# Moving the expert-weight staging buffers into main-loop tensors and deferring part of the setup arithmetic into the first pipeline steps

A Trainium2 kernel in raw Bass, reviewed for correctness before it was run.

## The reference

~~~python
import numpy as np
import jax
import jax.numpy as jnp
def _softmax(x, axis=-1):
    return jax.nn.softmax(x, axis=axis)
def _gelu(x):
    return jax.nn.gelu(x, approximate=True)
def _silu(x):
    return jax.nn.silu(x)
def _sigmoid(x):
    return jax.nn.sigmoid(x)
def _layernorm(x, axis=-1, eps=1e-05):
    m = jnp.mean(x, axis=axis, keepdims=True)
    v = jnp.var(x, axis=axis, keepdims=True)
    return (x - m) / jnp.sqrt(v + eps)
def _scatter_add(tgt, idx, src, axis=0):
    return tgt.at[idx].add(src)
def _segment_sum(src, seg, n):
    return jax.ops.segment_sum(src, seg, n)
kernel_name = 'mk_adaln_d1_jaxref_r4_c38039'
def setup_inputs(seed: int=0):
    np.random.seed(seed)
    _w = jnp.asarray
    def _L0_attn_setup():
        import jax, jax.numpy as jnp
        import numpy as np
        D_MODEL = 256
        N_HEADS = 16
        ORDER = 6
        P2 = 2 * ORDER - 1
        EPS_CLAMP = 1e-06
        EPS_DEN = 1e-07
        def _beta_np():
            j = np.arange(ORDER, dtype=np.float32)
            alpha = (j + 1.0) ** (-1.5)
            tail = np.flip(np.cumsum(np.flip(alpha)))
            beta = np.concatenate([np.zeros(1, np.float32), tail[1:].astype(np.float32), np.zeros(ORDER - 1, np.float32)])
            return beta / beta.sum()
        def _cheb(x):
            T = [jnp.ones_like(x), x]
            for _ in range(2, P2):
                T.append(2.0 * x * T[-1] - T[-2])
            return jnp.stack(T, axis=3)
        key = jax.random.key(seed)
        k1, k2, k3 = jax.random.split(key, 3)
        B, S, D = (2, 256, D_MODEL)
        x = jax.random.normal(k1, (B, S, D), dtype=jnp.float32)
        W_in = jax.random.normal(k2, (3 * D, D), dtype=jnp.float32) * 0.02
        W_out = jax.random.normal(k3, (D, D), dtype=jnp.float32) * 0.02
        return {'x': x, 'W_in': W_in, 'W_out': W_out}
    _L0_attn_in = _L0_attn_setup()
    def _L0_ffn_setup():
        import jax, jax.numpy as jnp
        import numpy as np
        E = 8
        K = 2
        key = jax.random.key(seed)
        ks = jax.random.split(key, 8)
        B, T, d = (4, 512, 256)
        h = 4 * d // E
        s = 0.02
        X = jax.random.normal(ks[0], (B, T, d), jnp.float32)
        routing_W = jax.random.normal(ks[1], (E, d), jnp.float32) * s
        expert_bias = jnp.zeros((E,), jnp.float32)
        sW1 = jax.random.normal(ks[2], (d, h), jnp.float32) * s
        sb1 = jnp.zeros((h,), jnp.float32)
        sW2 = jax.random.normal(ks[3], (h, d), jnp.float32) * s
        sb2 = jnp.zeros((d,), jnp.float32)
        rW1 = jax.random.normal(ks[4], (E, d, h), jnp.float32) * s
        rb1 = jnp.zeros((E, h), jnp.float32)
        rW2 = jax.random.normal(ks[5], (E, h, d), jnp.float32) * s
        rb2 = jnp.zeros((E, d), jnp.float32)
        return dict(X=X, routing_W=routing_W, expert_bias=expert_bias, sW1=sW1, sb1=sb1, sW2=sW2, sb2=sb2, rW1=rW1, rb1=rb1, rW2=rW2, rb2=rb2)
    _L0_ffn_in = _L0_ffn_setup()
    _L0_c = _w((lambda *s: np.random.randn(*s).astype(np.float32) * 0.05)(8, 256))
    _L0_wmod = _w((lambda *s: np.random.randn(*s).astype(np.float32) * 0.05)(256, 6 * 256) * 256 ** (-0.5))
    _d = {'L0_attn_x': _L0_attn_in['x'], 'L0_attn_W_in': _L0_attn_in['W_in'], 'L0_attn_W_out': _L0_attn_in['W_out'], 'L0_ffn_routing_W': _L0_ffn_in['routing_W'], 'L0_ffn_expert_bias': _L0_ffn_in['expert_bias'], 'L0_ffn_sW1': _L0_ffn_in['sW1'], 'L0_ffn_sb1': _L0_ffn_in['sb1'], 'L0_ffn_sW2': _L0_ffn_in['sW2'], 'L0_ffn_sb2': _L0_ffn_in['sb2'], 'L0_ffn_rW1': _L0_ffn_in['rW1'], 'L0_ffn_rb1': _L0_ffn_in['rb1'], 'L0_ffn_rW2': _L0_ffn_in['rW2'], 'L0_ffn_rb2': _L0_ffn_in['rb2'], 'L0_c': _L0_c, 'L0_wmod': _L0_wmod}
    _x0 = _d['L0_attn_x']
    _d['L0_attn_x'] = jax.random.normal(jax.random.fold_in(jax.random.key(seed), 1), (8, 1024, 256), dtype=_x0.dtype)
    del _x0
    return _d
def reference(L0_attn_x, L0_attn_W_in, L0_attn_W_out, L0_ffn_routing_W, L0_ffn_expert_bias, L0_ffn_sW1, L0_ffn_sb1, L0_ffn_sW2, L0_ffn_sb2, L0_ffn_rW1, L0_ffn_rb1, L0_ffn_rW2, L0_ffn_rb2, L0_c, L0_wmod):
    def _L0_attn_ref(x, W_in, W_out):
        import jax, jax.numpy as jnp
        import numpy as np
        D_MODEL = 256
        N_HEADS = 16
        ORDER = 6
        P2 = 2 * ORDER - 1
        EPS_CLAMP = 1e-06
        EPS_DEN = 1e-07
        def _beta_np():
            j = np.arange(ORDER, dtype=np.float32)
            alpha = (j + 1.0) ** (-1.5)
            tail = np.flip(np.cumsum(np.flip(alpha)))
            beta = np.concatenate([np.zeros(1, np.float32), tail[1:].astype(np.float32), np.zeros(ORDER - 1, np.float32)])
            return beta / beta.sum()
        def _cheb(x):
            T = [jnp.ones_like(x), x]
            for _ in range(2, P2):
                T.append(2.0 * x * T[-1] - T[-2])
            return jnp.stack(T, axis=3)
        B, S, D = x.shape
        H, Dh = (N_HEADS, D // N_HEADS)
        qkv = jnp.einsum('bsd,ed->bse', x, W_in)
        q, k, v = jnp.split(qkv, 3, axis=-1)
        q = q.reshape(B, S, H, Dh).transpose(0, 2, 1, 3)
        k = k.reshape(B, S, H, Dh).transpose(0, 2, 1, 3)
        v = v.reshape(B, S, H, Dh).transpose(0, 2, 1, 3)
        inv_sqrt_d = 1.0 / jnp.sqrt(jnp.float32(Dh))
        xq = jnp.clip(q * inv_sqrt_d, -1.0 + EPS_CLAMP, 1.0 - EPS_CLAMP)
        xk = jnp.clip(k * inv_sqrt_d, -1.0 + EPS_CLAMP, 1.0 - EPS_CLAMP)
        Tq = _cheb(xq)
        Tk = _cheb(xk)
        beta = jnp.asarray(_beta_np())
        Tv = Tk * v[:, :, :, None, :]
        kv_prefix = jnp.cumsum(Tv, axis=2)
        ks_prefix = jnp.cumsum(Tk.sum(axis=-1), axis=2)
        kv_beta = kv_prefix * beta[None, None, None, :, None]
        k_beta = ks_prefix * beta[None, None, None, :]
        num = (Tq * kv_beta).sum(axis=3)
        den = (Tq.sum(axis=-1) * k_beta).sum(axis=3)
        out_h = num / (den[..., None] + EPS_DEN)
        out = out_h.transpose(0, 2, 1, 3).reshape(B, S, H * Dh)
        return jnp.einsum('bsd,ed->bse', out, W_out)
    def _L0_ffn_ref(X, routing_W, expert_bias, sW1, sb1, sW2, sb2, rW1, rb1, rW2, rb2):
        import jax, jax.numpy as jnp
        import numpy as np
        E = 8
        K = 2
        B, T, d = X.shape
        shared = jax.nn.silu(X @ sW1 + sb1) @ sW2 + sb2
        logits = jnp.einsum('btd,ed->bte', X, routing_W) + expert_bias
        activation = jnp.sqrt(jax.nn.softplus(logits))
        top_vals, top_idx = jax.lax.top_k(activation, K)
        combine = jnp.sum(jax.nn.one_hot(top_idx, E, dtype=X.dtype) * top_vals[..., None], axis=-2)
        Xf = X.reshape(-1, d)
        cf = combine.reshape(-1, E)
        hdn = jax.nn.silu(jnp.einsum('nd,edh->enh', Xf, rW1) + rb1[:, None, :])
        y = jnp.einsum('enh,ehd->end', hdn, rW2) + rb2[:, None, :]
        routed = jnp.einsum('ne,end->nd', cf, y).reshape(B, T, d)
        return shared + routed
    x = L0_attn_x
    mod = (_silu(L0_c) @ L0_wmod).reshape(L0_c.shape[0], 6, 1, -1)
    sa, ca, ga, sb, cb, gb = (mod[:, 0], mod[:, 1], mod[:, 2], mod[:, 3], mod[:, 4], mod[:, 5])
    ga = (2 * (ga >= 0) - 1) * jnp.maximum(jnp.abs(ga), 0.25)
    gb = (2 * (gb >= 0) - 1) * jnp.maximum(jnp.abs(gb), 0.25)
    h = _layernorm(x, axis=-1) * (1 + ca) + sa
    x = x + ga * _L0_attn_ref(h, L0_attn_W_in, L0_attn_W_out)
    h = _layernorm(x, axis=-1) * (1 + cb) + sb
    x = x + gb * _L0_ffn_ref(h, L0_ffn_routing_W, L0_ffn_expert_bias, L0_ffn_sW1, L0_ffn_sb1, L0_ffn_sW2, L0_ffn_sb2, L0_ffn_rW1, L0_ffn_rb1, L0_ffn_rW2, L0_ffn_rb2)
    return x
_drawn_inputs = setup_inputs
def setup_inputs(seed=0):
    import zlib
    import numpy as np
    out = dict(_drawn_inputs(seed))
    spreads = {'L0_ffn_expert_bias': (0.0, 0.37),
     'L0_ffn_sb1': (0.0, 0.8),
     'L0_ffn_sb2': (0.0, 0.3),
     'L0_ffn_rb1': (0.0, 0.8),
     'L0_ffn_rb2': (0.0, 0.293)}
    factors = {'L0_attn_W_in': 8.0,
     'L0_attn_W_out': 8.0,
     'L0_ffn_sW1': 6.123,
     'L0_ffn_sW2': 5.803,
     'L0_ffn_rW1': 4.422,
     'L0_ffn_rW2': 4.147}
    for name, (base, spread) in spreads.items():
        noise = np.random.default_rng([zlib.crc32(name.encode()), seed]).standard_normal(out[name].shape)
        drawn = base * np.exp(spread * noise) if base else spread * noise
        out[name] = jnp.asarray(drawn.astype(out[name].dtype))
    for name, factor in factors.items():
        out[name] = (out[name] * factor).astype(out[name].dtype)
    return out
~~~

## The kernel before

This version passed the check below.

Parts that the change does not touch are left out, as marked.

~~~python
import concourse.bass as bass
from concourse import mybir
from contextlib import ExitStack
import numpy as np
B, S, D = 8, 1024, 256
P = 128
KD = D // P
H, DH = 16, 16
E = 8
NE = E + 1
HID = 4 * D // E
CT = 512
NT = CT // P
CB = S // CT
NC = B * CB
ORDER = 6
ND = ORDER - 1
CLIP = 1.0 - 1e-6
HPH = H // KD
QS = 32
SPL = 2 * (3 * E + 1)
LQ = 2 * QS
XS = 4
# ... lines 24 to 30 left out
GAMMA = chebyshev_weights()
# ... lines 32 to 37 left out
ROWS = head_rows()
CONSTS = {"ident": P, "headsum": 4 * QS, "densum": QS, "headsel": NT * KD * P, "kshift": 1, "rowmask": 2,
# ... lines 40 to 66 left out
def build(nc, x_d, w_in_d, w_out_d, rout_d, ebias_d, sw1_d, sb1_d, sw2_d, sb2_d,
          rw1_d, rb1_d, rw2_d, rb2_d, c_d, wmod_d, const_d, out_d):
    f32, f32r, bf16 = mybir.dt.float32, mybir.dt.float32r, mybir.dt.bfloat16
    ALU = mybir.AluOpType
    ACT = mybir.ActivationFunctionType
    AX = mybir.AxisListType
    EPS_LN, EPS_DEN = 1e-5, 1e-7
    ctx = ExitStack()
    with ctx:
        def sb(name, shape, dt=f32):
            return ctx.enter_context(nc.sbuf_tensor(name, shape, dt))
        def sem(name):
            return ctx.enter_context(nc.semaphore(name))
# ... lines 80 to 88 left out
        PC = ("-half", "half", "one", "eps", "1/D") + tuple(range(15, 0, -2))
# ... lines 90 to 101 left out
        gate_rows = nc.dram_tensor("gate_rows", [B, 2 * D], f32).ap()
# ... lines 103 to 115 left out
        NF = 18
# ... lines 117 to 135 left out
        NG = 3
# ... lines 137 to 139 left out
        used = [0]
        def tmp(n):
            v = flat[:, used[0]:used[0] + n]
            used[0] += n
            return v
        win_rows = tmp(6 * D).rearrange("p (m d) -> p m d", m=6)
        winT = tmp(KD * 3 * D).rearrange("p (k e) -> p k e", k=KD)
        wout_rows = tmp(2 * D).rearrange("p (m d) -> p m d", m=2)
        wmod = tmp(KD * 6 * D).rearrange("p (k n) -> p k n", k=KD)
        w1f = tmp(NE * KD * HID).rearrange("p (e k h) -> p e k h", e=NE, k=KD)
        cfself = tmp(E * P)
        c_rows = tmp(D)
        silu_c = tmp(D)
        scT = tmp(KD * B).rearrange("p (k b) -> p k b", k=KD)
        rt_rows = tmp(D)
        rtF = tmp(KD * QS).rearrange("p (k e) -> p k e", k=KD)
        b1_rows = tmp(HID)
        b1T = tmp(NE)
        eb = tmp(1)
        r2f, r2h, r2l = tmp(D), tmp(D), tmp(D)
        gsign, gneg, gabs, gfull = tmp(2 * D), tmp(2 * D), tmp(2 * D), tmp(2 * D)
        assert used[0] <= NF * KD * CT
        tr = [ctx.enter_context(nc.psum_tensor(f"tr{k}", [P, CT], f32)) for k in range(2)]
        ring = [ctx.enter_context(nc.psum_tensor(f"ring{k}", [P, CT], f32)) for k in range(2)]
        cfb = ctx.enter_context(nc.psum_tensor("cfb", [P, CT], f32))
        misc = ctx.enter_context(nc.psum_tensor("misc", [P, CT], f32))
        acc = [ctx.enter_context(nc.psum_tensor(f"acc{k}", [P, 2, D], f32)) for k in range(2)]
        x_loaded = [sem(f"x_loaded{p}") for p in range(CB)]
        stored = [sem(f"stored{p}") for p in range(CB)]
        stats_ready = [sem(f"stats{n}_ready") for n in range(2)]
        mv_steps = [sem(f"mean_var{n}_steps") for n in range(2)]
        rstd_ready = [sem(f"rstd{n}_ready") for n in range(2)]
# ... lines 172 to 195 left out
        log_parts = sem("logit_parts")
        exp_ready, inv2_ready = sem("exp_ready"), sem("inverse_of_2_plus_u")
        score_steps, rank_steps = sem("score_steps"), sem("rank_steps")
        split_steps = sem("split_steps")
        split_T, cf_ready = sem("combine_transposed"), sem("combine_rows")
        cfb_ready, hidw_ready = sem("combine_spread"), sem("hidden_weighted")
        expert_done = sem("expert_done")
        ffn_gated, fin_ready = sem("ffn_gated"), sem("output_ready")
        NSCORE, NRANK, NSPLIT, NMV = 19, 7, 7, 9
        b1_row = sem("expert_biases_of_row")
        gate_loaded = [sem("ga_loaded"), sem("gb_loaded")]
        x_v = x_d.rearrange("b (c t p) d -> b c p t d", c=CB, p=P)
        o_v = out_d.rearrange("b (c t p) d -> b c p t d", c=CB, p=P)
        ALL = dict(norm=True, qkv=True, attn=True, second=True, ffn=True)
        def some(*names):
            return {k: k in names for k in ALL}
        FIRST = [(0, 0, some("norm", "qkv", "attn")), (0, 1, some("norm", "qkv", "attn", "second"))]
        LAST = [(B - 1, 0, some("qkv", "attn", "second", "ffn")), (B - 1, 1, some("attn", "second", "ffn")),
                (B, 0, some("second", "ffn")), (B, 1, some("ffn"))]
        RING = ["e0", "e1", "e2", "k0", "k1", "q0", "q1", "e3", "e4", "e5", "v0", "v1", "e6", "e7", "e8"]
        USES = len(RING)
# ... lines 217 to 230 left out
        HALVES = ["k0", "k1", "q0", "q1", "v0", "v1"]
# ... lines 232 to 248 left out
        def inv_std(pool, n, i, p):
# ... lines 250 to 253 left out
            t = lambda k: ms[:, n, k]
            nc.gpsimd.tensor_tensor(t(0), m0, m1, ALU.add).then_inc(mv_steps[n], 1)
            nc.gpsimd.tensor_tensor(t(1), m0, m1, ALU.subtract).then_inc(mv_steps[n], 1)
            nc.gpsimd.tensor_tensor(t(2), s0, s1, ALU.add).then_inc(mv_steps[n], 1)
            pool.wait_ge(mv_steps[n], NMV * c + 3)
            nc.gpsimd.tensor_tensor(t(3), t(0), k_("half", NT), ALU.mult).then_inc(mv_steps[n], 1)
# ... lines 260 to 262 left out
            nc.gpsimd.tensor_tensor(t(6), t(4), t(4), ALU.mult).then_inc(mv_steps[n], 1)
            nc.gpsimd.tensor_tensor(t(7), t(5), k_("eps", NT), ALU.add).then_inc(mv_steps[n], 1)
            pool.wait_ge(mv_steps[n], NMV * c + 8)
            nc.gpsimd.tensor_tensor(t(8), t(6), t(7), ALU.add).then_inc(mv_steps[n], 1)
            pool.wait_ge(mv_steps[n], NMV * c + 9)
            nc.gpsimd.tensor_tensor(t(9), t(8), k_("-half", NT), ALU.pow).then_inc(rstd_ready[n], 1)
# ... lines 269 to 279 left out
        def normalise(dve, n, i, p):
# ... lines 281 to 287 left out
            last.then_inc(norm_ready[n], 1)
        def load(sp, i, p):
            ge(sp, x_loaded[p], 16 * i)
            sp.dma_start(xin_of(i, p), x_v[i, p]).then_inc(x_loaded[p], 16)
        in_win, in_wout, in_small, in_const, in_wmod, in_w1, in_w2, in_r2, in_gates = (
            sem(f"in_{n}") for n in ("win", "wout", "small", "const", "wmod", "w1", "w2", "r2", "gate_rows"))
# ... lines 294 to 299 left out
        with nc.Block() as block:
            @block.sync
            def _(sp):
                sp.dma_start(c_rows[0:B, :], c_d).then_inc(in_small, 16)
                sp.dma_start(rt_rows[0:E, :], rout_d).then_inc(in_small, 16)
                sp.dma_start(b1_rows[0:1, :], sb1_d.rearrange("(a h) -> a h", a=1)).then_inc(in_small, 16)
                sp.dma_start(b1_rows[1:NE, :], rb1_d).then_inc(in_small, 16)
                sp.dma_start(eb[0:E, :], ebias_d.rearrange("(e a) -> e a", a=1)).then_inc(in_small, 16)
                sp.dma_start(win_rows, w_in_d.rearrange("(m p) d -> p m d", p=P)).then_inc(in_win, 16)
                for p in range(CB):
                    load(sp, 0, p)
                sp.dma_start(wmod, wmod_d.rearrange("(k p) n -> p k n", p=P)).then_inc(in_wmod, 16)
                sp.dma_start(wout_rows, w_out_d.rearrange("(m p) d -> p m d", p=P)).then_inc(in_wout, 16)
                sp.dma_start(w1f[:, 0], sw1_d.rearrange("(k p) h -> p k h", p=P)).then_inc(in_w1, 16)
                sp.dma_start(w1f[:, 1:NE].rearrange("p e k h -> p (e k) h"),
                             rw1_d.rearrange("e (k p) h -> p (e k) h", p=P)).then_inc(in_w1, 16)
                sp.wait_ge(s_g2, 1)
                sp.dma_start(gate_rows, gfull[0:B, :]).then_inc(in_gates, 16)
                sp.wait_ge(in_gates, 16)
            @block.gpsimd
            def _(pool):
                for n, what in enumerate(PC):
                    value = {"-half": -0.5, "half": 0.5, "one": 1.0, "eps": EPS_LN, "1/D": 1.0 / D}.get(what) or 2.0 / what
                    nc.gpsimd.memset(pool_c[:, n:n + 1], value).then_inc(s_pow, 1)
                nc.gpsimd.memset(split[:, :, :], 1.0).then_inc(s_pow, 1)
                nc.gpsimd.memset(zero[:, :], 0.0).then_inc(s_pow, 1)
                nc.gpsimd.memset(logT[:, :], 0.0).then_inc(s_pow, 1)
                nc.gpsimd.memset(rtF, 0.0).then_inc(s_pow, 1)
                nc.gpsimd.memset(blog[:, :], 0.0).then_inc(s_pow, 1)
                pool.wait_ge(s_pow, len(PC) + 5)
                for p in range(CB):
                    inv_std(pool, 0, 0, p)
            @block.scalar
            def _(act):
                act.dma_start(const[:, :], const_d[:, 0:at]).then_inc(in_const, 16)
                act.dma_start(cfself, const_d[:, at:at + E * P]).then_inc(in_const, 16)
                act.dma_start(w2[:, 0], sw2_d).then_inc(in_w2, 16)
                act.dma_start(w2[:, 1:NE], rw2_d.rearrange("e h d -> h e d")).then_inc(in_w2, 16)
                for half in range(2):
                    r = half * (SPL // 2)
                    for copy in range(3):
                        act.dma_start(r2f[r + copy * E:r + (copy + 1) * E, :], rb2_d).then_inc(in_r2, 16)
                    act.dma_start(r2f[r + 3 * E:r + 3 * E + 1, :],
                                  sb2_d.rearrange("(a d) -> a d", a=1)).then_inc(in_r2, 16)
                act.wait_ge(in_small, 5 * 16)
                nc.scalar.activation(silu_c[0:B, :], c_rows[0:B, :], ACT.Silu).then_inc(s_silu, 1)
# ... lines 346 to 351 left out
                act.wait_ge(s_winT, 6)
                nc.scalar.activation(winH[:, :, :], winT, ACT.Copy).then_inc(s_hi, 1)
                for m in range(2):
                    act.wait_ge(s_tr, 8 + m)
                    for k in range(KD):
                        last = nc.scalar.activation(wo[:, k, m * P:(m + 1) * P], ring[m % 2][:, k * P:(k + 1) * P],
                                                    ACT.Copy)
                    last.then_inc(s_wo, 1)
                act.wait_ge(in_w1, 32)
                nc.scalar.activation(w1H[:, :, :, :], w1f, ACT.Copy).then_inc(s_hi, 1)
                act.wait_ge(s_wo, 2)
            @block.vector
            def _(dve):
                dve.wait_ge(s_tr, 1)
                nc.vector.tensor_copy(scT, tr[0][:, 0:KD * B].rearrange("p (k b) -> p k b", k=KD)).then_inc(s_scT, 1)
                dve.wait_ge(s_pow, len(PC) + 5)
                nc.vector.tensor_copy(rtF[:, :, 0:E], tr[0][:, 64:64 + KD * E].rearrange("p (k e) -> p k e", k=KD)).then_inc(s_rtT, 1)
                nc.vector.tensor_copy(b1T, tr[0][:, 128:128 + NE]).then_inc(s_b1T, 1)
                dve.wait_ge(s_rtT, 1)
                nc.vector.tensor_copy(rt[:, :, 0], rtF).then_inc(s_rtT, 1)
                dve.wait_ge(s_rtT, 2)
                nc.vector.tensor_tensor(rt[:, :, 1], rtF, rt[:, :, 0].bitcast(f32), ALU.subtract).then_inc(s_rtT, 1)
                token_stats(dve, 0, 0, 0)
                dve.wait_ge(s_modps, 1)
# ... lines 376 to 380 left out
                g = acc[0][0:B].rearrange("p g d -> p (g d)")
                nc.vector.tensor_scalar(gsign[0:B], g, 0.0, 2.0, ALU.is_ge, ALU.mult).then_inc(s_g1, 1)
                nc.vector.tensor_scalar(gneg[0:B], g, -1.0, 0.25, ALU.mult, ALU.max).then_inc(s_g1, 1)
                dve.wait_ge(s_g1, 2)
                nc.vector.tensor_tensor(gabs[0:B], g, gneg[0:B], ALU.max).then_inc(s_g1, 1)
                dve.wait_ge(s_g1, 3)
                nc.vector.scalar_tensor_tensor(out=gfull[0:B], in0=gsign[0:B], scalar=-1.0, in1=gabs[0:B],
                                               op0=ALU.add, op1=ALU.mult).then_inc(s_g2, 1)
                normalise(dve, 0, 0, 0)
                token_stats(dve, 0, 0, 1)
                dve.wait_ge(s_hi, 1)
                nc.vector.tensor_tensor(winL[:, :, :], winT, winH[:, :, :].bitcast(f32), ALU.subtract)
                dve.wait_ge(s_hi, 2)
                nc.vector.tensor_tensor(w1L[:, :, :, :], w1f, w1H[:, :, :, :].bitcast(f32), ALU.subtract)
                dve.wait_ge(s_bias, 1)
                nc.vector.tensor_copy(bqkv[:, :, :], misc[:, 128:128 + 6 * B].rearrange("p (m b) -> p m b", m=6))
                dve.wait_ge(s_b1T, 1)
                nc.vector.tensor_tensor(b1.rearrange("p b m -> p m b"), misc[:, 192:192 + NE * B].rearrange("p (m b) -> p m b", m=NE),
                                        b1T.unsqueeze(2).to_broadcast([P, NE, B]), ALU.add)
                nc.vector.tensor_scalar(blog[0:E, :], misc[0:E, 320:320 + B], eb[0:E, :], None, ALU.add)
                dve.wait_ge(in_r2, 8 * 16)
                nc.vector.tensor_copy(r2[:, :], r2f[0:SPL, :]).then_inc(s_r2, 1)
                dve.wait_ge(s_r2, 1)
                nc.vector.tensor_tensor(r2l[0:SPL, :], r2f[0:SPL, :], r2[:, :].bitcast(f32), ALU.subtract).then_inc(s_r2, 1)
                nc.vector.tensor_scalar(r2h[0:SPL, :], r2[:, :].bitcast(f32), cv["rowmask"][0:SPL, 0:1], None,
                                        ALU.mult).then_inc(s_r2, 1)
                dve.wait_ge(s_r2, 3)
                nc.vector.scalar_tensor_tensor(out=r2[:, :], in0=r2l[0:SPL, :], scalar=cv["rowmask"][0:SPL, 1:2],
                                               in1=r2h[0:SPL, :], op0=ALU.mult, op1=ALU.add).then_inc(s_r2, 1)
                nc.vector.tensor_copy(cfsel[:, :, :], cfself[0:SPL // 2, :].rearrange("p (e m) -> p e m", e=E)).then_inc(s_r2, 1)
                dve.wait_ge(s_r2, 5)
                dve.wait_ge(in_w2, 32)
            @block.tensor
            def _(pe):
                pe.wait_ge(in_const, 32)
                pe.wait_ge(in_small, 5 * 16)
                pe.wait_ge(s_silu, 1)
                for k in range(KD):
                    nc.tensor.transpose(tr[0][:, k * B:(k + 1) * B], silu_c[0:B, k * P:(k + 1) * P], ident[0:B, 0:B])
                    nc.tensor.transpose(tr[0][:, 64 + k * E:64 + (k + 1) * E], rt_rows[0:E, k * P:(k + 1) * P],
                                        ident[0:E, 0:E])
                nc.tensor.transpose(tr[0][:, 128:128 + NE], b1_rows[0:NE, :], ident[0:NE, 0:NE]).then_inc(s_tr, 1)
                pe.wait_ge(in_win, 16)
                for m in range(6):
# ... lines 425 to 447 left out
                for k in range(KD):
                    last = nc.tensor.matmul(acc[0][0:B], scT[:, k], gcols[:, k], start=(k == 0), stop=(k == KD - 1))
                last.then_inc(s_gps, 1)
                pe.wait_ge(s_mods, 1)
                pe.wait_ge(s_winT, 6)
                pe.wait_ge(in_w1, 32)
                pe.wait_ge(s_rtT, 1)
                for m in range(6):
                    for k in range(KD):
                        nc.tensor.matmul(misc[:, 128 + m * B:128 + (m + 1) * B], winT[:, k, m * P:(m + 1) * P],
                                         mods[:, 0, k], start=(k == 0), stop=(k == KD - 1))
                for e in range(NE):
                    for k in range(KD):
                        nc.tensor.matmul(misc[:, 192 + e * B:192 + (e + 1) * B], w1f[:, e, k], mods[:, 2, k],
                                         start=(k == 0), stop=(k == KD - 1))
                for k in range(KD):
                    last = nc.tensor.matmul(misc[0:E, 320:320 + B], rtF[:, k, 0:E], mods[:, 2, k],
                                            start=(k == 0), stop=(k == KD - 1))
                last.then_inc(s_bias, 1)
        block = ctx.enter_context(nc.Block())
        @block.sync
        def _(sp):
            def store(i, p):
                sp.wait_ge(fin_ready, 2 * number(i, p) + 2)
                sp.dma_start(o_v[i, p], fin[:, :, :]).then_inc(stored[p], 16)
            def load_gate(i, which):
                sp.dma_start(gates[:, which], gate_rows[i, which * D:(which + 1) * D].partition_broadcast(P)) \
                    .then_inc(gate_loaded[which], 16)
            def step(i, p, stores, loads):
                if p == 0:
                    if loads or i < B:
                        if not isinstance(i, int) or i:
                            sp.wait_ge(x1_ready, 2 * number(i, 0))
                        load_gate(i, 0)
                    if stores:
# ... lines 483 to 485 left out
                if loads:
                    sp.wait_ge(x1_ready, 2 * number(i, p) + 2)
                    load(sp, i + 2, p)
            for p in range(CB):
# ... lines 490 to 498 left out
            for p in range(CB):
                sp.wait_ge(stored[p], 16 * B)
        @block.gpsimd
        def _(pool):
            g = nc.gpsimd
            def add_orders(i, p):
                c = number(i, p)
                pool.wait_ge(products, ND * c + 2)
                g.tensor_tensor(f(W), f(W), f(W + 1), ALU.add).then_inc(added, 1)
                pool.wait_ge(products, ND * c + 4)
                g.tensor_tensor(f(W + 2), f(W + 2), f(W + 3), ALU.add).then_inc(added, 1)
                pool.wait_ge(added, 3 * c + 2)
                g.tensor_tensor(f(W), f(W), f(W + 2), ALU.add).then_inc(added, 1)
            def scores(i, p):
                c = number(i, p)
# ... lines 514 to 554 left out
            def add_residual(i, p):
                c = number(i, p)
                for h in range(2):
                    pool.wait_ge(ffn_gated, 2 * c + h + 1)
                    o = fin[:, 2 * h:2 * h + 2]
                    g.tensor_tensor(o, o, x1[:, p, 2 * h:2 * h + 2], ALU.add).then_inc(fin_ready, 1)
            def step(i, p, st):
                if st["second"]:
# ... lines 563 to 581 left out
        def _(act):
            a = nc.scalar
            def highs(n, i, p):
                c = number(i, p)
                for k in range(KD):
                    act.wait_ge(transposed[n], 2 * c + k + 1)
                    out = n1H[:, k] if n == 0 else n2H[:, p, k]
                    a.activation(out, tr[k][:, :], ACT.Copy,
                                 scale=col(mods[:, 2 * n + 1, k], i)).then_inc(high_ready[n], 1)
            def copy_qkv(i, p, use, half):
                at, bank = use[half]
# ... lines 593 to 596 left out
                a.activation(feat[:, (K0 + p, Q0 + p, V0)[m // 2], m % 2], ring[bank][:, :], ACT.Identity,
                             bias=col(bqkv[:, (2, 3, 0, 1, 4, 5)[m]], i)).then_inc(ring_copied, 1)
            def square(i, p, q, which):
                c = number(i, p)
# ... lines 601 to 607 left out
                else:
                    act.wait_ge(squares, 6 * c + 3 * q + 1)
                    a.activation(f((qa, qb)[which - 1]), f(s), ACT.Square,
                                 bias=cv["biases"][:, which - 1:which]).then_inc(squares, 1)
            def scale_even(i, p):
                c = number(i, p)
                act.wait_ge(squares, 6 * c + 6)
                act.wait_ge(odd_ready, 4 * c + 3)
                a.activation(f(QSQ), f(QSQ), ACT.Copy, scale=GAMMA[1], bias=-0.5 * GAMMA[1]).then_inc(even_scaled, 1)
                a.activation(f(QA), f(QA), ACT.Copy, scale=GAMMA[3], bias=-0.125 * GAMMA[3]).then_inc(even_scaled, 1)
            def row_biases(i, use):
                act.wait_ge(ring_copied, use["e0"][0])
                a.activation(b1row[:, :], b1[:, i] if isinstance(i, int) else b1[:, bass.ds(i, 1)].rearrange("p a e -> p (a e)"),
                             ACT.Copy).then_inc(b1_row, 1)
            def hidden(i, p, use, e):
                at, bank = use[f"e{e}"]
                act.wait_ge(ring_filled, at + 1)
                if e == 0 and p == 0:
                    act.wait_ge(b1_row, i + 1)
                a.activation(hid[:, e % NG], ring[bank][:, :], ACT.Silu,
                             bias=b1row[:, e:e + 1]).then_inc(ring_copied, 1)
            def copy_logits(i, p):
                c = number(i, p)
                act.wait_ge(logits_ready, c + 1)
                ge(act, log_tok, c)
                a.activation(logT[0:LQ, :], misc[0:LQ, :], ACT.Identity, bias=col(blog, i)).then_inc(logT_ready, 1)
            def exps(i, p):
                c = number(i, p)
# ... lines 636 to 638 left out
            def combine_rows(i, p):
                c = number(i, p)
                act.wait_ge(split_T, c + 1)
                a.activation(cfB[:, :], misc[0:SPL // 2, :], ACT.Copy).then_inc(cf_ready, 1)
                a.activation(cfR[:, :], misc[0:SPL, :], ACT.Copy).then_inc(cf_ready, 1)
            def step(i, p, st):
                use = ring_of(i, p, st)
                nxt, prev, exp = later(i, p, 1), later(i, p, -1), later(i, p, -2)
                qkv, attn_, second, ffn = st["qkv"], st["attn"], st["second"], st["ffn"]
                def silu(e):
                    if ffn:
                        hidden(*exp, use, e)
                def copy(half):
                    if qkv:
                        copy_qkv(*nxt, use, half)
                if ffn and exp[1] == 0:
                    row_biases(exp[0], use)
                silu(0)
                silu(1)
                if qkv:
                    highs(0, *nxt)
                silu(2)
                if attn_:
                    scale_even(i, p)
                for half in HALVES[:4]:
                    copy(half)
# ... lines 665 to 672 left out
                silu(5)
                copy("v0")
                copy("v1")
                for e in range(6, NE):
                    silu(e)
                if qkv:
                    for q in range(2):
                        for which in range(3):
                            square(*nxt, q, which)
                if second:
                    combine_rows(*prev)
            highs(0, 0, 0)
            for half in HALVES:
                copy_qkv(0, 0, CHUNK0, half)
            for q in range(2):
                for which in range(3):
                    square(0, 0, q, which)
            for i, p, st in FIRST:
                step(i, p, st)
            with act.Fori(1, B - 1) as i:
                for p in range(CB):
                    step(i, p, ALL)
            for i, p, st in LAST:
                step(i, p, st)
        @block.vector
        def _(dve):
            v = nc.vector
            def lows(n, i, p):
                c = number(i, p)
                for k in range(KD):
# ... lines 703 to 705 left out
                    v.scalar_tensor_tensor(out=out, in0=tr[k][:, :], scalar=col(mods[:, 2 * n + 1, k], i),
                                           in1=hi.bitcast(f32), op0=ALU.mult, op1=ALU.subtract).then_inc(low_ready[n], 1)
            def clip(i, p, use, q):
                dve.wait_ge(ring_copied, use[("k1", "q1")[q]][0] + 1)
                x = (K0, Q0)[q] + p
                v.tensor_scalar(f(x), f(x), CLIP, -CLIP, ALU.min, ALU.max).then_inc(clipped, 1)
            def odd(i, p, q):
# ... lines 713 to 717 left out
                v.scalar_tensor_tensor(out=f(t3), in0=f(s), scalar=-0.75, in1=f(x),
                                       op0=ALU.add, op1=ALU.mult).then_inc(odd_ready, 1)
                v.scalar_tensor_tensor(out=f(t5), in0=f(t5), scalar=-0.078125, in1=f(x),
                                       op0=ALU.add, op1=ALU.mult).then_inc(odd_ready, 1)
            ORDERS = (0, 1, 3, 2, 4)
            def weigh(i, p, j):
# ... lines 724 to 730 left out
                elif n == 1 or n == 3:
                    v.scalar_tensor_tensor(out=f(W + n), in0=f(KS if n == 1 else KA), scalar=-0.5 if n == 1 else -0.125,
                                           in1=val, op0=ALU.add, op1=ALU.mult).then_inc(weighted, 1)
                else:
                    dve.wait_ge(odd_ready, 4 * c + n // 2)
                    v.tensor_tensor(f(W + n), f(KT3 if n == 2 else KT5), val, ALU.mult).then_inc(weighted, 1)
            def prefix(i, p, j):
                c = number(i, p)
# ... lines 739 to 746 left out
            def carry_over(i, p):
                if p == 0:
                    dve.wait_ge(scanned, ND * number(i, p) + ND)
                    v.tensor_copy(carry[:, :, :], feat[:, W:W + ND, :, CT - 1]).then_inc(carried, 1)
            def order_product(i, p, n):
                c = number(i, p)
# ... lines 753 to 757 left out
                if n in (1, 3):
                    dve.wait_ge(even_scaled, 2 * c + (n + 1) // 2)
                    v.tensor_tensor(w, w, f(QSQ if n == 1 else QA), ALU.mult).then_inc(products, 1)
                else:
                    if n:
# ... lines 763 to 765 left out
            def den_products(i, p):
# ... lines 767 to 770 left out
                v.tensor_tensor_scan(prod[:, :], cv["kshift"].to_broadcast([P, CT]), tr[0][:, :],
                                     kcarry[:, :] if p else 0.0, ALU.add, ALU.add).then_inc(ksum_ready, 1)
                dve.wait_ge(summed, 2 * c + 2)
                dve.wait_ge(ksum_ready, c + 1)
                if p == 0:
                    v.tensor_copy(kcarry[:, :], prod[:, CT - 1:CT]).then_inc(kcarried, 1)
                    dve.wait_ge(kcarried, i + 1)
                v.tensor_tensor(prod[:, :], tr[1][:, :], prod[:, :], ALU.mult).then_inc(prod_ready, 1)
            def invert(i, p):
                c = number(i, p)
                dve.wait_ge(den_ready, c + 1)
                v.tensor_scalar(denom[:, 0], misc[:, 0:P], EPS_DEN, None, ALU.add).then_inc(den_eps, 1)
                dve.wait_ge(den_eps, c + 1)
                v.reciprocal(denom[:, 1], denom[:, 0]).then_inc(den_inv, 1)
            def finish_numerator(i, p):
                dve.wait_ge(added, 3 * number(i, p) + 3)
                dve.wait_ge(products, ND * number(i, p) + ND)
                v.tensor_tensor(f(W), f(W), f(W + 4), ALU.add).then_inc(numerator, 1)
            def divide(i, p):
                c = number(i, p)
# ... lines 791 to 794 left out
            def residual(i, p):
# ... lines 796 to 802 left out
                for h in range(2):
                    dve.wait_ge(gated_ready, 2 * c + h + 1)
                    v.tensor_tensor(x1[:, p, 2 * h:2 * h + 2], gated[:, h], xin_of(i, p)[:, 2 * h:2 * h + 2],
                                    ALU.add).then_inc(x1_ready, 1)
            def logit_parts(i, p):
                c = number(i, p)
                dve.wait_ge(log_tok, c + 1)
                ge(dve, score_steps, NSCORE * c)
                terms = misc.rearrange("p (t q e) -> p t e q", t=NT, q=P // QS)[:, :, 0:E, 0:LQ // QS]
                v.tensor_reduce(route[:, L_].rearrange("p (t e) -> p t e", t=NT), terms, AX.X, ALU.add).then_inc(log_parts, 1)
                dve.wait_ge(log_parts, 3 * c + 1)
                v.scalar_tensor_tensor(out=route[:, NEG], in0=route[:, L_], scalar=-1.0, in1=route[:, L_],
                                       op0=ALU.mult, op1=ALU.min).then_inc(log_parts, 1)
                v.tensor_scalar(route[:, MX], route[:, L_], 0.0, None, ALU.max).then_inc(log_parts, 1)
            def inverse2(i, p):
                c = number(i, p)
                dve.wait_ge(exp_ready, c + 1)
                v.tensor_scalar(route[:, DN], route[:, U], 2.0, None, ALU.add).then_inc(inv2_ready, 1)
                dve.wait_ge(inv2_ready, 2 * c + 1)
                v.reciprocal(route[:, RC], route[:, DN]).then_inc(inv2_ready, 1)
            def choose(i, p):
# ... lines 824 to 836 left out
                dve.wait_ge(rank_steps, at + 4)
                v.tensor_tensor(pair[:, 0], pair[:, 0], pair[:, 1], ALU.add).then_inc(rank_steps, 1)
                dve.wait_ge(rank_steps, at + 5)
                v.tensor_reduce(rank[:, :], pair[:, 0].rearrange("p t e j -> p (t e) j"), AX.X,
                                ALU.add).then_inc(rank_steps, 1)
                dve.wait_ge(rank_steps, at + 6)
                ge(dve, split_steps, NSPLIT * c)
                v.scalar_tensor_tensor(out=route[:, CF], in0=rank[:, :], scalar=2.0, in1=route[:, AC],
                                       op0=ALU.is_lt, op1=ALU.mult).then_inc(rank_steps, 1)
            def weigh_hidden(i, p, use, e):
                c = number(i, p)
                dve.wait_ge(ring_copied, use[f"e{e}"][0] + 1)
                dve.wait_ge(cfb_ready, E * c + e)
                v.tensor_tensor(hid[:, e % NG], hid[:, e % NG], cfb[:, :], ALU.mult).then_inc(hidw_ready, 1)
            def output(i, p):
                c = number(i, p)
                dve.wait_ge(expert_done, NE * c + NE)
                dve.wait_ge(gate_loaded[1], 16 * (i + 1))
                ge(dve, stored[1 - p], 16 * (i + p))
                for h in range(2):
                    v.tensor_tensor(fin[:, 2 * h:2 * h + 2], acc[h][:, :, :], gate(1), ALU.mult).then_inc(ffn_gated, 1)
            def step(i, p, st):
                use = ring_of(i, p, st)
# ... lines 860 to 920 left out
                expert(8)
                if attn_:
                    finish_numerator(i, p)
                    divide(i, p)
                if ffn:
                    output(*exp)
                if qkv:
                    odd(*nxt, 0)
                    odd(*nxt, 1)
            lows(0, 0, 0)
            normalise(dve, 0, 0, 1)
            for q in range(2):
                clip(0, 0, CHUNK0, q)
            for q in range(2):
                odd(0, 0, q)
            for i, p, st in FIRST:
                step(i, p, st)
            for p in range(CB):
                step(1, p, ALL)
            with dve.Fori(2, B - 1) as i:
                for p in range(CB):
                    step(i, p, ALL)
            for i, p, st in LAST:
                step(i, p, st)
        @block.tensor
        def _(pe):
            mm = nc.tensor.matmul
# ... lines 948 to 1045 left out
            def expert_up(i, p, use, e):
                at, bank = use[f"e{e}"]
                pe.wait_ge(ring_copied, at - 1)
                split_product(ring[bank][:, :], halves(w1H[:, e]), halves(w1L[:, e]),
                              halves(n2H[:, p]), halves(n2L[:, p])).then_inc(ring_filled, 1)
            def spread_weights(i, p, e):
                mm(cfb[:, :], cfsel[:, e - 1], cfB[:, :], start=True, stop=True).then_inc(cfb_ready, 1)
            def second_biases(i, p):
                c = number(i, p)
# ... lines 1055 to 1059 left out
            def expert_down(i, p, use, e):
                c = number(i, p)
                if e == 0:
                    pe.wait_ge(ring_copied, use["e0"][0] + 1)
                else:
                    pe.wait_ge(hidw_ready, E * c + e)
# ... lines 1066 to 1071 left out
            def step(i, p, st):
# ... lines 1073 to 1077 left out
                        if e + 2 < NE:
                            expert_up(*exp, use, e + 2)
                        expert_down(*exp, use, e)
                if ffn:
                    expert_up(*exp, use, 0)
                    expert_up(*exp, use, 1)
                    second_biases(*exp)
                if qkv:
                    transposes(0, *nxt)
                expert(0)
                if qkv:
                    for half in HALVES[:4]:
                        project(*nxt, use, half)
                expert(1)
                if second:
                    transposes(1, *prev, behind_norm=qkv)
                expert(2)
                if second:
                    route_logits(*prev)
# ... lines 1097 to 1110 left out
                if attn_:
                    spread_inverse(i, p)
                expert(6)
                expert(7)
                expert(8)
                if attn_:
                    project_out(i, p)
                if second:
                    combine_by_expert(*prev, attn_)
            transposes(0, 0, 0)
            for half in HALVES:
                project(0, 0, CHUNK0, half)
            for i, p, st in FIRST:
                step(i, p, st)
            for p in range(CB):
                step(1, p, ALL)
            with pe.Fori(2, B - 1) as i:
                for p in range(CB):
                    step(i, p, ALL)
            for i, p, st in LAST:
                step(i, p, st)
_INS = ['L0_attn_x', 'L0_attn_W_in', 'L0_attn_W_out', 'L0_ffn_routing_W', 'L0_ffn_expert_bias', 'L0_ffn_sW1',
        'L0_ffn_sb1', 'L0_ffn_sW2', 'L0_ffn_sb2', 'L0_ffn_rW1', 'L0_ffn_rb1', 'L0_ffn_rW2', 'L0_ffn_rb2', 'L0_c',
        'L0_wmod']
def kernel(**inputs):
# ... lines 1136 to 1139 left out
    for name in _INS:
        a = np.ascontiguousarray(inputs[name])
        arrays[f"in_{name}"] = a
        args.append(nc.dram_tensor(f"in_{name}", a.shape, mybir.dt.from_np(a.dtype), kind="ExternalInput").ap())
    a = constants()
    arrays["in_constants"] = a
    args.append(nc.dram_tensor("in_constants", a.shape, mybir.dt.float32, kind="ExternalInput").ap())
    args.append(nc.dram_tensor("out", (B, S, D), mybir.dt.float32, kind="ExternalOutput").ap())
# ... lines 1148 to 1151 left out
~~~

## The change

The setup block did work that the first attention steps do not need: the low halves of the expert weights, the second-layer bias split, the expert and router bias products. The change stages these inputs in `hid`, `x1` and `fin`, which the pipeline first writes later, and runs the arithmetic inside the main block. The bias products go through the idle `cfb` bank in step (0, 0). Three new semaphores hand the results over, and the per-row bias copy `row_biases` moves from the start of a step to the end of the preceding one.

~~~diff
--- before.py
+++ after.py
@@ -145,21 +145,27 @@
         win_rows = tmp(6 * D).rearrange("p (m d) -> p m d", m=6)
         winT = tmp(KD * 3 * D).rearrange("p (k e) -> p k e", k=KD)
         wout_rows = tmp(2 * D).rearrange("p (m d) -> p m d", m=2)
         wmod = tmp(KD * 6 * D).rearrange("p (k n) -> p k n", k=KD)
-        w1f = tmp(NE * KD * HID).rearrange("p (e k h) -> p e k h", e=NE, k=KD)
-        cfself = tmp(E * P)
         c_rows = tmp(D)
         silu_c = tmp(D)
         scT = tmp(KD * B).rearrange("p (k b) -> p k b", k=KD)
         rt_rows = tmp(D)
-        rtF = tmp(KD * QS).rearrange("p (k e) -> p k e", k=KD)
-        b1_rows = tmp(HID)
-        b1T = tmp(NE)
-        eb = tmp(1)
-        r2f, r2h, r2l = tmp(D), tmp(D), tmp(D)
         gsign, gneg, gabs, gfull = tmp(2 * D), tmp(2 * D), tmp(2 * D), tmp(2 * D)
         assert used[0] <= NF * KD * CT
+        late, at_late = hid.rearrange("p g t -> p (g t)"), [0]
+        def tmp_late(n):
+            v = late[:, at_late[0]:at_late[0] + n]
+            at_late[0] += n
+            return v
+        w1f = [tmp_late(KD * HID).rearrange("p (k h) -> p k h", k=KD)] \
+            + [x1[:, e // (E // 2), e % (E // 2)].rearrange("p (k h) -> p k h", k=KD) for e in range(E)]
+        w1f_routed = x1.rearrange("p s t (k h) -> p (s t) k h", k=KD)
+        cfself = fin.rearrange("p t d -> p (t d)")
+        b1_rows, b1T, eb = tmp_late(HID), tmp_late(NE), tmp_late(1)
+        rtF = tmp_late(KD * QS).rearrange("p (k e) -> p k e", k=KD)
+        r2f, r2h, r2l = tmp_late(D), tmp_late(D), tmp_late(D)
+        assert at_late[0] <= NG * CT and NT * D == KD * HID * (E // 2) and E * P == NT * D
         tr = [ctx.enter_context(nc.psum_tensor(f"tr{k}", [P, CT], f32)) for k in range(2)]
         ring = [ctx.enter_context(nc.psum_tensor(f"ring{k}", [P, CT], f32)) for k in range(2)]
         cfb = ctx.enter_context(nc.psum_tensor("cfb", [P, CT], f32))
         misc = ctx.enter_context(nc.psum_tensor("misc", [P, CT], f32))
@@ -201,8 +207,9 @@
         cfb_ready, hidw_ready = sem("combine_spread"), sem("hidden_weighted")
         expert_done = sem("expert_done")
         ffn_gated, fin_ready = sem("ffn_gated"), sem("output_ready")
         NSCORE, NRANK, NSPLIT, NMV = 19, 7, 7, 9
+        late_products, late_biases, late_weights = (sem(f"late_{n}") for n in ("bias_products", "biases", "weights"))
         b1_row = sem("expert_biases_of_row")
         gate_loaded = [sem("ga_loaded"), sem("gb_loaded")]
         x_v = x_d.rearrange("b (c t p) d -> b c p t d", c=CB, p=P)
         o_v = out_d.rearrange("b (c t p) d -> b c p t d", c=CB, p=P)
@@ -309,10 +316,10 @@
                 for p in range(CB):
                     load(sp, 0, p)
                 sp.dma_start(wmod, wmod_d.rearrange("(k p) n -> p k n", p=P)).then_inc(in_wmod, 16)
                 sp.dma_start(wout_rows, w_out_d.rearrange("(m p) d -> p m d", p=P)).then_inc(in_wout, 16)
-                sp.dma_start(w1f[:, 0], sw1_d.rearrange("(k p) h -> p k h", p=P)).then_inc(in_w1, 16)
-                sp.dma_start(w1f[:, 1:NE].rearrange("p e k h -> p (e k) h"),
+                sp.dma_start(w1f[0], sw1_d.rearrange("(k p) h -> p k h", p=P)).then_inc(in_w1, 16)
+                sp.dma_start(w1f_routed.rearrange("p e k h -> p (e k) h"),
                              rw1_d.rearrange("e (k p) h -> p (e k) h", p=P)).then_inc(in_w1, 16)
                 sp.wait_ge(s_g2, 1)
                 sp.dma_start(gate_rows, gfull[0:B, :]).then_inc(in_gates, 16)
                 sp.wait_ge(in_gates, 16)
@@ -357,9 +364,10 @@
                         last = nc.scalar.activation(wo[:, k, m * P:(m + 1) * P], ring[m % 2][:, k * P:(k + 1) * P],
                                                     ACT.Copy)
                     last.then_inc(s_wo, 1)
                 act.wait_ge(in_w1, 32)
-                nc.scalar.activation(w1H[:, :, :, :], w1f, ACT.Copy).then_inc(s_hi, 1)
+                nc.scalar.activation(w1H[:, 0], w1f[0], ACT.Copy)
+                nc.scalar.activation(w1H[:, 1:NE], w1f_routed, ACT.Copy).then_inc(s_hi, 1)
                 act.wait_ge(s_wo, 2)
             @block.vector
             def _(dve):
                 dve.wait_ge(s_tr, 1)
@@ -389,28 +397,10 @@
                 normalise(dve, 0, 0, 0)
                 token_stats(dve, 0, 0, 1)
                 dve.wait_ge(s_hi, 1)
                 nc.vector.tensor_tensor(winL[:, :, :], winT, winH[:, :, :].bitcast(f32), ALU.subtract)
-                dve.wait_ge(s_hi, 2)
-                nc.vector.tensor_tensor(w1L[:, :, :, :], w1f, w1H[:, :, :, :].bitcast(f32), ALU.subtract)
                 dve.wait_ge(s_bias, 1)
                 nc.vector.tensor_copy(bqkv[:, :, :], misc[:, 128:128 + 6 * B].rearrange("p (m b) -> p m b", m=6))
-                dve.wait_ge(s_b1T, 1)
-                nc.vector.tensor_tensor(b1.rearrange("p b m -> p m b"), misc[:, 192:192 + NE * B].rearrange("p (m b) -> p m b", m=NE),
-                                        b1T.unsqueeze(2).to_broadcast([P, NE, B]), ALU.add)
-                nc.vector.tensor_scalar(blog[0:E, :], misc[0:E, 320:320 + B], eb[0:E, :], None, ALU.add)
-                dve.wait_ge(in_r2, 8 * 16)
-                nc.vector.tensor_copy(r2[:, :], r2f[0:SPL, :]).then_inc(s_r2, 1)
-                dve.wait_ge(s_r2, 1)
-                nc.vector.tensor_tensor(r2l[0:SPL, :], r2f[0:SPL, :], r2[:, :].bitcast(f32), ALU.subtract).then_inc(s_r2, 1)
-                nc.vector.tensor_scalar(r2h[0:SPL, :], r2[:, :].bitcast(f32), cv["rowmask"][0:SPL, 0:1], None,
-                                        ALU.mult).then_inc(s_r2, 1)
-                dve.wait_ge(s_r2, 3)
-                nc.vector.scalar_tensor_tensor(out=r2[:, :], in0=r2l[0:SPL, :], scalar=cv["rowmask"][0:SPL, 1:2],
-                                               in1=r2h[0:SPL, :], op0=ALU.mult, op1=ALU.add).then_inc(s_r2, 1)
-                nc.vector.tensor_copy(cfsel[:, :, :], cfself[0:SPL // 2, :].rearrange("p (e m) -> p e m", e=E)).then_inc(s_r2, 1)
-                dve.wait_ge(s_r2, 5)
-                dve.wait_ge(in_w2, 32)
             @block.tensor
             def _(pe):
                 pe.wait_ge(in_const, 32)
                 pe.wait_ge(in_small, 5 * 16)
@@ -453,17 +443,10 @@
                 pe.wait_ge(in_w1, 32)
                 pe.wait_ge(s_rtT, 1)
                 for m in range(6):
                     for k in range(KD):
-                        nc.tensor.matmul(misc[:, 128 + m * B:128 + (m + 1) * B], winT[:, k, m * P:(m + 1) * P],
+                        last = nc.tensor.matmul(misc[:, 128 + m * B:128 + (m + 1) * B], winT[:, k, m * P:(m + 1) * P],
                                          mods[:, 0, k], start=(k == 0), stop=(k == KD - 1))
-                for e in range(NE):
-                    for k in range(KD):
-                        nc.tensor.matmul(misc[:, 192 + e * B:192 + (e + 1) * B], w1f[:, e, k], mods[:, 2, k],
-                                         start=(k == 0), stop=(k == KD - 1))
-                for k in range(KD):
-                    last = nc.tensor.matmul(misc[0:E, 320:320 + B], rtF[:, k, 0:E], mods[:, 2, k],
-                                            start=(k == 0), stop=(k == KD - 1))
                 last.then_inc(s_bias, 1)
         block = ctx.enter_context(nc.Block())
         @block.sync
         def _(sp):
@@ -615,9 +598,10 @@
                 act.wait_ge(odd_ready, 4 * c + 3)
                 a.activation(f(QSQ), f(QSQ), ACT.Copy, scale=GAMMA[1], bias=-0.5 * GAMMA[1]).then_inc(even_scaled, 1)
                 a.activation(f(QA), f(QA), ACT.Copy, scale=GAMMA[3], bias=-0.125 * GAMMA[3]).then_inc(even_scaled, 1)
             def row_biases(i, use):
-                act.wait_ge(ring_copied, use["e0"][0])
+                if use:
+                    act.wait_ge(ring_copied, use["e8"][0] + 1)
                 a.activation(b1row[:, :], b1[:, i] if isinstance(i, int) else b1[:, bass.ds(i, 1)].rearrange("p a e -> p (a e)"),
                              ACT.Copy).then_inc(b1_row, 1)
             def hidden(i, p, use, e):
                 at, bank = use[f"e{e}"]
@@ -650,10 +634,8 @@
                         hidden(*exp, use, e)
                 def copy(half):
                     if qkv:
                         copy_qkv(*nxt, use, half)
-                if ffn and exp[1] == 0:
-                    row_biases(exp[0], use)
                 silu(0)
                 silu(1)
                 if qkv:
                     highs(0, *nxt)
@@ -678,8 +660,10 @@
                 if qkv:
                     for q in range(2):
                         for which in range(3):
                             square(*nxt, q, which)
+                if p == 1 and (not isinstance(i, int) or i < B):
+                    row_biases(i, use if ffn else None)
                 if second:
                     combine_rows(*prev)
             highs(0, 0, 0)
             for half in HALVES:
@@ -687,8 +671,10 @@
             for q in range(2):
                 for which in range(3):
                     square(0, 0, q, which)
             for i, p, st in FIRST:
+                if number(i, p) == 1:
+                    act.wait_ge(late_biases, 2)
                 step(i, p, st)
             with act.Fori(1, B - 1) as i:
                 for p in range(CB):
                     step(i, p, ALL)
@@ -926,16 +912,40 @@
                     output(*exp)
                 if qkv:
                     odd(*nxt, 0)
                     odd(*nxt, 1)
+            def low_weights():
+                nc.vector.tensor_tensor(w1L[:, 0], w1f[0], w1H[:, 0].bitcast(f32), ALU.subtract).then_inc(late_weights, 1)
+                nc.vector.tensor_tensor(w1L[:, 1:NE], w1f_routed, w1H[:, 1:NE].bitcast(f32),
+                                        ALU.subtract).then_inc(late_weights, 1)
+                dve.wait_ge(in_r2, 8 * 16)
+                nc.vector.tensor_copy(r2[:, :], r2f[0:SPL, :]).then_inc(s_r2, 1)
+                dve.wait_ge(s_r2, 1)
+                nc.vector.tensor_tensor(r2l[0:SPL, :], r2f[0:SPL, :], r2[:, :].bitcast(f32), ALU.subtract).then_inc(s_r2, 1)
+                nc.vector.tensor_scalar(r2h[0:SPL, :], r2[:, :].bitcast(f32), cv["rowmask"][0:SPL, 0:1], None,
+                                        ALU.mult).then_inc(s_r2, 1)
+                dve.wait_ge(s_r2, 3)
+                nc.vector.scalar_tensor_tensor(out=r2[:, :], in0=r2l[0:SPL, :], scalar=cv["rowmask"][0:SPL, 1:2],
+                                               in1=r2h[0:SPL, :], op0=ALU.mult, op1=ALU.add).then_inc(s_r2, 1)
+                nc.vector.tensor_copy(cfsel[:, :, :], cfself[0:SPL // 2, :].rearrange("p (e m) -> p e m", e=E)).then_inc(late_weights, 1)
+            def biases_out():
+                dve.wait_ge(late_products, 1)
+                v.tensor_tensor(b1.rearrange("p b m -> p m b"), cfb[:, 0:NE * B].rearrange("p (m b) -> p m b", m=NE),
+                                b1T.unsqueeze(2).to_broadcast([P, NE, B]), ALU.add).then_inc(late_biases, 1)
+                v.tensor_scalar(blog[0:E, :], cfb[0:E, 128:128 + B], eb[0:E, :], None, ALU.add).then_inc(late_biases, 1)
             lows(0, 0, 0)
             normalise(dve, 0, 0, 1)
+            low_weights()
             for q in range(2):
                 clip(0, 0, CHUNK0, q)
             for q in range(2):
                 odd(0, 0, q)
             for i, p, st in FIRST:
                 step(i, p, st)
+                if number(i, p) == 0:
+                    biases_out()
+                    dve.wait_ge(late_biases, 2)
+                    dve.wait_ge(late_weights, 3)
             for p in range(CB):
                 step(1, p, ALL)
             with dve.Fori(2, B - 1) as i:
                 for p in range(CB):
@@ -1083,8 +1093,10 @@
                     expert_up(*exp, use, 1)
                     second_biases(*exp)
                 if qkv:
                     transposes(0, *nxt)
+                if isinstance(i, int) and number(i, p) == 0:
+                    bias_products()
                 expert(0)
                 if qkv:
                     for half in HALVES[:4]:
                         project(*nxt, use, half)
@@ -1116,13 +1128,23 @@
                 if attn_:
                     project_out(i, p)
                 if second:
                     combine_by_expert(*prev, attn_)
+            def bias_products():
+                for e in range(NE):
+                    for k in range(KD):
+                        mm(cfb[:, e * B:(e + 1) * B], w1f[e][:, k], mods[:, 2, k], start=(k == 0), stop=(k == KD - 1))
+                for k in range(KD):
+                    last = mm(cfb[0:E, 128:128 + B], rtF[:, k, 0:E], mods[:, 2, k], start=(k == 0), stop=(k == KD - 1))
+                last.then_inc(late_products, 1)
             transposes(0, 0, 0)
             for half in HALVES:
                 project(0, 0, CHUNK0, half)
             for i, p, st in FIRST:
                 step(i, p, st)
+            pe.wait_ge(late_weights, 3)
+            pe.wait_ge(s_r2, 4)
+            pe.wait_ge(in_w2, 32)
             for p in range(CB):
                 step(1, p, ALL)
             with pe.Fori(2, B - 1) as i:
                 for p in range(CB):
~~~

## The check

The check is the build for the chip, then a run in the instruction-level simulator with its race detector on. The run must end, and the outputs must be finite and agree with the reference within bounds. The ways it can end:

A. it passes
B. a data race: two accesses to the same memory (SBUF, PSUM or DRAM) that nothing orders, a PSUM bank conflict among them
C. a semaphore race: a wait that different increments can meet, or an increment or clear that is not ordered with a wait and can change what the wait sees
D. deadlock or hang: instructions wait on each other for ever, whether the build finds the cycle, the simulator stops, or the run times out
E. NaN or inf turns up in an output or on the way
F. wrong values: finite, but they differ from the reference by more than the check allows
G. a read of memory that was never written or still holds another tile's data, or an access out of bounds
H. the build refuses the kernel: no space, an operand or instruction that the hardware rules do not allow, or a check of the builder such as low-precision accumulation
I. the chip stops the program with an error

## The review, before the run

**Space and shapes.** `hid` offers NG·CT = 1536 columns. The late pieces take 256 + 128 + 9 + 1 + 64 + 768 = 1226. `x1` holds 8 × 256 columns, one KD·HID block per routed expert, and `w1f_routed` views the same bytes in the same order. `cfself` is 1024 columns, exactly `fin`. The visible uses of `hid`, `x1` and `fin` point to plain fp32.

**`x1` (routed weights).** Readers are ACT in setup, DVE in `low_weights`, and PE in `bias_products`. The first overwrite should be the residual of chunk (0, 0). PE issues `project_out(i, p)` last in step (0, 0), so that residual belongs to the `second` part of step (0, 1). Before that step DVE has passed `late_products` ≥ 1 (PE reads finished), `late_biases` ≥ 2 and `late_weights` ≥ 3. This is ordered.

**`hid`.** The first overwrite is ACT's `hidden` in step (1, 0). ACT passed `act.wait_ge(late_biases, 2)` before step (0, 1). Those increments follow every DVE read of `w1f[0]`, `r2f/r2h/r2l`, `b1T` and `eb`, and, through `late_products`, PE's reads of `w1f[0]` and `rtF`. The `r2f` DMAs are covered by `dve.wait_ge(in_r2, 8 * 16)`: two halves of four transfers.

**`fin`.** `cfself` is read by the third `late_weights` increment. The first `output` is in step (1, 0), behind DVE's wait for 3.

**Setup waits that were removed.** `w1H` is now read without a wait on `s_hi` ≥ 2. Even if the block end did not drain, `lows(0, 0, 0)` needs ACT's later `highs(0, 0, 0)`, and it precedes `low_weights` on DVE. `bqkv` has no increment, but ACT reads it only after `ring_filled`, which follows PE's use of DVE's later `lows`. `w2` now has `pe.wait_ge(in_w2, 32)` (two DMAs) before the first step with `ffn`.

**Counts.** `s_r2` gets four increments and PE waits for 4; the fifth became a `late_weights` increment, which totals 3. `late_biases` totals 2. The visible code has no leftover wait for `s_r2` ≥ 5; one in an omitted line would hang.

**`cfb`.** The nine bias groups use columns 0–71 and the router group 128–135. They run one after another, each with its own start and stop. A later start clears only written-bits, not data (the Trainium skill, "PSUM — Partial Sum Buffer"), so finished groups survive. The next writer is `spread_weights` in step (1, 0). It consumes `cfB` from ACT's `combine_rows`, which is after ACT's `late_biases` wait and so after DVE's reads. In visible code nothing else uses `cfb` in step (0, 0).

**`b1row`.** Row 0 is copied at the end of step (0, 1), rows 1–6 in the loop, and row 7 in step (7, 1), for eight increments. Step (8, 0) waits for `b1_row` ≥ 8. Step (8, 1) is excluded by `i < B`. Each copy waits for `use["e8"][0] + 1`, so all biased activations of the old row have finished. Step (0, 1) passes `None`, and no earlier reader exists.

**Deadlock.** DVE's `biases_out` needs only PE work from step (0, 0), which PE issues before `expert(0)`. ACT's extra wait needs DVE to finish step (0, 0), which consumes ACT work of that same step. PE's wait before step (1, 0) needs the early `low_weights`. There is no cycle.

**Other readers.** `blog` is first used by `copy_logits` under `second`, after ACT's wait. `w1L`, `cfsel` and `r2` are first used under `ffn`, after PE's waits. `rtF` is still memset in full before use. The arithmetic is unchanged.

**Least trusted place.** This is the borrowing of `hid`, `x1`, `fin` and `cfb` during steps (0, 0) and (0, 1). Omitted attention or normalisation code could use one of them earlier than the visible stages suggest.

A 82%, B 7%, C 2%, D 2%, E 1%, F 2%, G 1%, H 3%, I 0%.

Forecast: A

## The result

The version passed the check.

## Which parts matter

Each of these was run through the same check:

- the change without its part at lines 691 to 938 (from `step(i, p, st)`) of the kernel before: read memory that it had not written, or went out of bounds ("RuntimeError: Attempt to read data for sbuf tensor b1 (id: 20) accessed memory that's uninitialized")

## Why

The passing run shows that no race, hang, unwritten read or excess error turned up in this program. The orderings below are read from the code. The one run with a part left out removed a producer and a wait together, so no ordering is tested alone.

**`b1` and `blog`.** Setup no longer writes `b1`, and of `blog` it writes only the zeros of the `nc.gpsimd.memset`. `biases_out` writes their values on the Vector engine after `step` (0, 0), behind `dve.wait_ge(late_products, 1)`. The first visible reader of `b1` is `row_biases`, called when `p == 1`, which makes it the end of step (0, 1). `act.wait_ge(late_biases, 2)` stands before that step.

The run without lines 691 to 938 lost that ACT wait together with `low_weights`, `biases_out` and their calls. It stopped on a read of uninitialised `b1`. This confirms that nothing else fills `b1` before it is read. It does not show what the ACT wait alone is worth, because the writes were removed with it. Dropping only that wait was not run. Other work of step (0, 1) may already order the two, since ACT's `copy_qkv` in that step takes projections that use DVE's `lows`, which DVE issues after its own wait for `late_biases`; the lines that would show this are left out.

**`hid`.** It holds `w1f[0]`, `b1_rows`, `b1T`, `eb`, `rtF` and the `r2` pieces, 1226 of 1536 columns. The first visible overwrite is ACT's `hidden` in step (1, 0). ACT has by then passed `late_biases` ≥ 2. Those increments stand on DVE behind `low_weights` and behind the wait for PE's `late_products`, so the DVE and PE uses come first.

**`x1` and `fin`.** DVE is the engine that first overwrites both in the visible code, in `residual` and `output`. Before step (0, 1) it passes `late_biases` ≥ 2 and `late_weights` ≥ 3. Its own reads are then done, and `late_products` covers PE's reads of the routed weights.

**Arrival of the staged data.** The only DMA semaphore that `low_weights` waits for is `in_r2`. The other transfers are covered through PE. DVE's `dve.wait_ge(s_bias, 1)` follows PE's `pe.wait_ge(in_w1, 32)`, and `dve.wait_ge(s_tr, 1)` follows `pe.wait_ge(in_const, 32)` and `pe.wait_ge(in_small, 5 * 16)`. `w1H` is covered because `lows(0, 0, 0)` depends on ACT's `highs(0, 0, 0)`, which follows the conversion on ACT.

**PE's use of the results.** `pe.wait_ge(late_weights, 3)`, `pe.wait_ge(s_r2, 4)` and `pe.wait_ge(in_w2, 32)` stand before step (1, 0), the first with `ffn`. The visible increments add up to exactly 3, 4 and 32. The fifth `s_r2` increment became the third of `late_weights`. A wait left at `s_r2` ≥ 5 would never be met (not run).

**`cfb`.** The bias groups run one after another, each with its own `start`. A later `start` clears written-bits and leaves finished sums in place. The next visible writer, `spread_weights`, needs `cfB` from ACT's `combine_rows`. ACT issues that after its wait for `late_biases`, so DVE has read the bank.

**`b1row`.** Row `i` is copied at the end of step (i, 1), after `use["e8"][0] + 1` when that step has experts. The eight copies meet `act.wait_ge(b1_row, i + 1)` for rows 0 to 7. Placed before `silu(8)` with its wait, the copy would hang, because ACT itself supplies that `ring_copied` increment; without the wait, the remaining experts would get the next row's biases (neither was run).

The evidence does not settle which of these waits are needed one by one. It also does not show the left-out attention and routing code, where other uses of the borrowed tensors would lie.

## On a chip

The code drops `dve.wait_ge(s_b1T, 1)`, so DVE's read of `b1T` in `biases_out` rests on the Vector instructions and the other waits between it and the write; the Trainium skill ("VectorE: DVE Perf Modes") says that a same-engine read straight after a write can be stale on trn2, and that one intervening instruction removed this when measured. No chip run is shown for this kernel.

## The review in hindsight

The forecast was right. The deciding step was to treat each borrowed tensor separately and name its first later writer, then show that the writer's engine had passed a wait covering every late reader. For `hid` that was "ACT passed `act.wait_ge(late_biases, 2)` before step (0, 1)". The count of `b1_row` copies and the split of `s_r2` into four plus one ruled out a hang on those counts in the visible code.

One gap is real. The review traced who reads the staged bytes last, but for DVE's late reads it named only the `in_r2` transfers. It did not say what guarantees that the `w1f`, `cfself` and `eb` transfers have landed. The code does: `dve.wait_ge(s_bias, 1)` and `dve.wait_ge(s_tr, 1)` both stand behind PE's waits on those DMAs. The conclusion was unaffected.

In the run with a part left out, without the deferred Vector work, the reader of `b1` meets memory that nothing has written.

## What to carry to other kernels

When setup arithmetic is moved into the main pipeline, list every reader of each result and check that its engine waits, directly or through another engine, for the new producer; the run without the deferred Vector work stopped on the unwritten `b1`. When staging data borrows a tensor that the pipeline writes later, find the first later writer and the wait that puts it behind every late reader, and find separately the wait that proves the staging DMA landed. Recount any semaphore whose increments were divided between an old name and a new one.
